# A change to a kernel

A Trainium2 kernel in raw Bass. Each change is traced through the code before it is run; then its result is given, and at the end why.

## The inputs

From the reference program:

~~~python
kernel_name = 'mk_gnn_preln_d4_gnn_r16_9c8155'
~~~

The reference program's inputs, by name, type and shape:

~~~text
x: float32 [3125, 64]
src: int32 [100000]
dst: int32 [100000]
edge_attr_64: float32 [100000, 64]
L0_gnn_W: float32 [8, 64, 64]
L0_gnn_a: float32 [8, 128, 1]
L0_gnn_merge_kernel: float32 [512, 64]
L1_gnn_w1_l: float32 [64, 64]
L1_gnn_b1: float32 [64]
L1_gnn_w1_r: float32 [64, 64]
L1_gnn_w2_l: float32 [64, 64]
L1_gnn_b2: float32 [64]
L1_gnn_w2_r: float32 [64, 64]
L2_gnn_W: float32 [64, 128]
L2_gnn_b: float32 [64]
L3_gnn_W_att: float32 [64, 512]
L3_gnn_att_src: float32 [8, 64]
L3_gnn_att_dst: float32 [8, 64]
L3_gnn_bias_att: float32 [64]
L3_gnn_W1: float32 [64, 128]
L3_gnn_b1: float32 [128]
L3_gnn_W2: float32 [128, 64]
L3_gnn_b2: float32 [64]
L3_gnn_ln1_g: float32 [64]
L3_gnn_ln1_b: float32 [64]
L3_gnn_ln2_g: float32 [64]
L3_gnn_ln2_b: float32 [64]
~~~

## The kernel

This version passes the check below. Parts that the changes do not touch are left out, as marked.

~~~python
import math
from contextlib import ExitStack
import concourse.bass as bass
from concourse import mybir
from concourse.bass import OrderedEngineSet
F32 = mybir.dt.float32
BF16 = mybir.dt.bfloat16
F16 = mybir.dt.float16
I32 = mybir.dt.int32
ALU = mybir.AluOpType
ACT = mybir.ActivationFunctionType
AX = mybir.AxisListType
N, E, F, H = 3125, 100000, 64, 8
P = 125
W = N // P
# ... lines 16 to 31 stand in the diff
EARLY = 2
# ... lines 33 to 39 stand in the diff
TB = (TILES + TILE - 1) // TILE
RING = 12
PACK = 16
FIELD = 8
BLK = 128
J = 16
NW = W * BLK // J
STEPS3 = TILES + NW - 1
KJ = -(-STEPS3 // PACK) * PACK
STEPS = 4
BLOCKS = [(0, 7), (7, 6), (13, 6), (19, 6)]
WIDEST = 7
PAIR = 2
IN_BANK = 4
# ... lines 54 to 56 left out
PART = 64
NP = -(-TILES // PART)
# ... lines 59 to 65 left out
        self.eng, self.sem, self.n = eng, sem, 0
# ... lines 67 to 70 left out
def rounds(nc, eng, step, load, steps, u):
    last = steps // u - 1
    def one_round(q):
        if load:
            values = load(q)
            for j in range(u):
                step(q, j, values[j])
        else:
            for j in range(u):
                step(q, j)
    one_round(0)
    with nc.Fori(1, last, 1, engines=OrderedEngineSet([eng.engine]), hint_back_edge=True) as q:
        one_round(q)
    one_round(last)
def early(q, j, n):
    return isinstance(q, int) and q == 0 and j < n
def over(ap, shape):
    return ap.to_broadcast(list(shape))
class SharedSems:
    def __init__(self, nc, stack, n):
        self.nc, self.used = nc, 0
        self.all = [stack.enter_context(nc.semaphore(f"shared{i}")) for i in range(n)]
        assert [x.num for x in self.all] == list(range(self.all[0].num, self.all[0].num + n))
    def reset(self):
        if self.used:
            first = self.all[0].num
            self.nc.all_engine_barrier(sems_to_clear=range(first, first + self.used))
        self.used = 0
# ... lines 99 to 101 left out
class Scope:
# ... lines 103 to 106 left out
    def sb(self, name, shape, dt=F32):
        return self.stack.enter_context(self.nc.sbuf_tensor(f"{self.tag}_{name}", shape, dt))
    def ps(self, name, shape=(128, 512)):
        return self.stack.enter_context(self.nc.psum_tensor(f"{self.tag}_{name}", list(shape), F32))
    def sem(self, name):
        return self.shared.take()
    def sems(self, name, n):
        return [self.sem(f"{name}{i}") for i in range(n)]
    def pool_dma_sems(self, name, n):
        return [self.stack.enter_context(self.nc.semaphore(f"{self.tag}_{name}{i}")) for i in range(n)]
# ... lines 117 to 121 left out
        last = v.memset(weights[:, i:i + 1], float(2 ** (FIELD + i - 1) if i else 1))
# ... lines 123 to 126 left out
class Unpack:
    def __init__(self, nc, engine, kind, words, count):
        self.nc, self.engine, self.kind, self.words, self.count, self.last = nc, engine, kind, words, count, -1
    def window(self, k):
        assert k == self.last + 1
        self.last = k
        if k % PACK == 0:
            _, values = self.nc.values_load_multi_w_load_instructions(
                self.words[0:1, k // PACK:k // PACK + 1], engines=[self.kind], min_val=0, max_val=2 ** (FIELD + PACK - 1) - 1,
                skip_runtime_bounds_check_because="pack_windows makes words of FIELD + PACK - 1 bits")
# ... lines 137 to 142 left out
    def place(self, k, window, ring):
        low, high = max(0, k - self.count + 1) // ring, min(k, TILES - 1) // ring
        if low == high:
            place = window * -1 + (k - low * ring)
        else:
            past = self.engine.snap(window * -1 + (k - high * ring))
            place = past + (past < 0) * ring
        return self.engine.snap(place).with_bounds(min_val=0, max_val=ring - 1)
# ... lines 151 to 154 left out
def layer_norm(nc, own, s, x, y, relu=True):
# ... lines 156 to 169 left out
    own(v.tensor_tensor(y, s.cen[:, :, :], over(s.var[:, :].unsqueeze(2), (P, W, F)), ALU.mult))
    if relu:
        own(v.tensor_scalar(y, y, 0.0, None, ALU.max))
def norm_root(nc, act, s, n):
    act.wait_ge(s.var_ready, n)
    nc.scalar.activation(s.root[:, :], s.var[:, :], ACT.Sqrt).then_inc(s.root_ready, 1)
def set_up(nc, m, io):
    with ExitStack() as stack:
        s = Scope(nc, stack, "setup", m.shared)
# ... lines 179 to 211 stand in the diff
            own(g.memset(m.ones[:, :], 1.0))
            own(g.affine_select(out=m.upto[:, :], in_=m.ones[:, :], compare_op=ALU.is_ge, fill=0.0,
# ... lines 214 to 220 stand in the diff
            nc.vector.tensor_copy(m.node_iota[:, :], ints[:, :])
            nc.vector.tensor_copy(m.step_iota[:, :], step_ints[:, 0:KV])
            nc.vector.tensor_copy(m.tile_iota[:, :], step_ints[:, :])
            nc.vector.tensor_copy(m.node_row[:, :], step_ints[:, 0:P])
            nc.vector.tensor_copy(m.window_iota[:, :], step_ints[:, 0:J])
            nc.vector.tensor_copy(m.code_iota[:, :].rearrange("p (b d) -> p b d", d=D),
                                  step_ints[0:P, 0:CW].rearrange("p (d b) -> p b d", d=D))
            nc.vector.tensor_copy(m.group_iota[:, :], group_ints[:, :])
# ... lines 229 to 261 stand in the diff
            own(v.scalar_tensor_tensor(mask[:, :], win[:, :], -float(P), key[:, :], ALU.mult, ALU.add))
# ... lines 263 to 276 stand in the diff
                own(v.memset(spare[:, j:KV:DEEP], float(V + j)))
            own(v.tensor_tensor(spare[:, :], spare[:, :], t.window_f[0:1, :], ALU.subtract))
# ... lines 279 to 296 stand in the diff
        tables = Tables(nc, s, m)
        count = Count(nc, s, m)
        block = stack.enter_context(nc.Block())
        tables.write(block, count)
class Count:
# ... lines 302 to 316 stand in the diff
    def uses(q, j):
# ... lines 318 to 355 stand in the diff
        def add(q, j):
            k, b = UV * q + j, j % 2
            dve.wait_ge(self.count_ready, k + 1)
            if early(q, j, 1):
                v.tensor_copy(self.sum[0][:, :, :], self.ps[0][0:P, :, 0:CW // 2]).then_inc(self.sum_ready, 1)
                return
            dve.wait_ge(self.sum_ready, k)
            if not early(q, j, DEEP):
                dve.wait_ge(self.sum_out[j % DEEP], 16 * self.uses(q, j))
            v.scalar_tensor_tensor(self.sum[j % DEEP][:, :, :], self.sum[(j - 1) % DEEP][:, :, :],
                                   m.fine.same[0:P, bass.ds(k, 1)], self.ps[b][0:P, :, 0:CW // 2],
# ... lines 367 to 378 stand in the diff
        rounds(nc, dve, step, None, KV, UV)
        add(KV // UV - 1, UV - 1)
    def act(self, act):
# ... lines 382 to 391 stand in the diff
            act.wait_ge(self.off_ready, k + 1)
            nc.scalar.activation(self.src_hot[b][:, :, :], self.off[b][:, :, :], ACT.Relu, scale=-1.0,
                                 bias=m.ones[0:P, 0:1]).then_inc(self.src_hot_ready, 1)
        rounds(nc, act, step, None, KV, UV)
    def pe(self, pe):
        nc = self.nc
        def step(q, j):
            k, b = UV * q + j, j % 2
            pe.wait_ge(self.src_hot_ready, k + 1)
            pe.wait_ge(self.hot_ready, k + 1)
            if not early(q, j, 2):
                pe.wait_ge(self.sum_ready, k - 1)
            for t in range(T):
                for c in range(2):
                    last = nc.tensor.matmul(self.ps[b][0:P, c, 0:CW // 2], self.src_hot[b][:, t, :],
                                            self.pair_hot[b][:, t, c * (CW // 2):(c + 1) * (CW // 2)],
                                            start=(t == 0), stop=(t == T - 1))
            last.then_inc(self.count_ready, 1)
        rounds(nc, pe, step, None, KV, UV)
class Tables:
    def __init__(self, nc, s, m):
        self.nc, self.s, self.m = nc, s, m
        norm_scratch(s)
        used = DEEP * CW
# ... lines 416 to 425 left out
    def write(self, block, count):
        nc, m, s = self.nc, self.m, self.s
        @block.vector
        def _(dve):
            own = Own(dve, self.own_sem)
            v = nc.vector
            layer_norm(nc, own, s, m.x[:, :, :], m.h[:, :, :])
            v.memset(s.mean[:, 0:1], 0.0).then_inc(self.h_ready, 1)
            dve.wait_ge(self.vec_ready, 1)
            v.tensor_copy(self.vec[:, :], self.ps_v[0:F, 0:2 * H]).then_inc(self.vec_copied, 1)
            dve.wait_ge(self.scores_ready, 1)
            far = self.ps_s[0:P, 0:W * H].rearrange("p (w h) -> p w h", h=H)
            own(v.tensor_scalar(m.far_past[:, :, :], far, -0.8, None, ALU.mult))
            own(v.tensor_scalar(m.far_left[:, :, :], far, -1.0, 2.0, ALU.mult, ALU.add))
            count.dve(dve)
# ... lines 441 to 470 left out
        def _(act):
            norm_root(nc, act, s, 1)
            for c in range(self.chunks):
                act.wait_ge(self.turned, c + 1)
                n = P * (min(4 * c + 4, W) - 4 * c)
                nc.scalar.activation(self.h_turned[:, 4 * c * P:4 * c * P + n], self.ps_t[c % 2][0:F, 0:n],
                                     ACT.Copy).then_inc(self.copied, 1)
            for c in range(self.chunks):
                act.wait_ge(self.rows_ready, c + 1)
                n = P * (min(4 * c + 4, W) - 4 * c)
                for a, scale in enumerate((1.0, 0.2)):
                    nc.scalar.activation(self.score_rows[:, a, 4 * c * P:4 * c * P + n], self.ps_t[c % 2][0:H, 0:n],
                                         ACT.Copy, scale=scale).then_inc(self.rows_copied, 1)
            count.act(act)
        @block.sync
        def _(sp):
            sp.wait_ge(self.rows_copied, 2 * self.chunks)
            sp.dma_start(m.score_rows.rearrange("a h n -> h a n"), self.score_rows).then_inc(self.written, 16)
            count.sp(sp)
            sp.wait_ge(self.written, 16)
def attend(nc, m, tag):
    blocks = [(p, w0, n) for p in range(0, H, PAIR) for w0, n in BLOCKS]
    steps = [(b, w) for b in range(len(blocks)) for w in range(W)]
    with ExitStack() as stack:
        s = Scope(nc, stack, tag, m.shared)
        size, used = WIDEST * P, 0
        z, near, raw, laid = [], [], [], []
        for group, n, columns in ((z, ZS, PAIR * size), (near, 2, 2 * PAIR * size), (raw, RAWS, size), (laid, 2, size)):
# ... lines 499 to 509 left out
        near_in, raw_in = s.sems("near_in", 2), s.sems("raw_in", RAWS)
        h_ready, laid_out, added, bent, raised = (s.sem(n) for n in ("h_ready", "laid_out", "added", "bent", "raised"))
        count_ready, weighed, summed, evicted = (s.sem(n) for n in ("count_ready", "weighed", "summed", "evicted"))
        blank, value_ready, value_copied = s.sem("blank"), s.sem("value_ready"), s.sem("value_copied")
        heads_ready, inv_ready, shared, gathered, kept = (
            s.sem(n) for n in ("heads_ready", "inv_ready", "shared", "gathered", "kept"))
        block = stack.enter_context(nc.Block())
# ... lines 517 to 547 left out
        def _(pool):
            g = nc.gpsimd
            g.memset(value[:, :, :], 0.0).then_inc(blank, 1)
            pool.wait_ge(blank, 1)
            g.memset(value[F:F + 1, :, F:F + 1], 1.0).then_inc(blank, 1)
            pool.wait_ge(blank, 2)
# ... lines 554 to 563 left out
            for k, (b, w) in enumerate(steps):
# ... lines 565 to 568 left out
                g.tensor_copy(laid[k % 2][:, 0:n * P].rearrange("p (b v d) -> p b v d", b=n, d=D),
                              raw[k % RAWS][:, 0:n * P].rearrange("p (v b d) -> p b v d", b=n, d=D)).then_inc(laid_out, 1)
# ... lines 571 to 574 left out
        def _(dve):
# ... lines 576 to 588 left out
            def weigh(k):
# ... lines 590 to 592 left out
                for c in range(2):
                    lo, hi = per * c * P, min(per * (c + 1), n) * P
# ... lines 595 to 622 left out
        def _(act):
# ... lines 624 to 634 left out
            def evict(b):
# ... lines 636 to 639 left out
                whole, rest = n // IN_BANK, n % IN_BANK
# ... lines 641 to 646 left out
            act.wait_ge(blank, 2)
            nc.scalar.activation(value[0:F, :, 0:F], head_ps[0:F, 0, :].rearrange("p (h f) -> p h f", h=H), ACT.Copy).then_inc(value_copied, 1)
# ... lines 649 to 657 left out
        def _(pe):
# ... lines 659 to 671 left out
            def add_up(k):
# ... lines 673 to 677 left out
                for c in range(-(-n // IN_BANK)):
                    lo, hi = c * IN_BANK * P, min((c + 1) * IN_BANK, n) * P
# ... lines 680 to 704 left out
class Counts:
    def __init__(self, nc, stack, m):
# ... lines 707 to 710 left out
        self.first, self.per = [0, n], n
        self.loads = [x for x in range(2 * n) if not n <= x < n + HELD]
# ... lines 713 to 717 left out
        arena = m.arena[0:P, :].rearrange("p (i v c) -> p i v c", i=HELD, c=CW)
        self.sb = [arena[:, i, :, :] for i in range(HELD)]
# ... lines 720 to 722 left out
    def load(self, sp, x):
        w, n = self.chunks[self.order[x]]
        b = self.buffer[x]
        for lo, hi in ((0, WIDE), (WIDE, P)):
# ... lines 727 to 729 left out
def count_sum(nc, m, tag, turn_no, with_tiles=False):
# ... lines 731 to 733 left out
    with ExitStack() as stack:
# ... lines 735 to 737 left out
        ps = [s.ps(f"ps{i}") for i in range(2)]
        turned_ps = [s.ps(f"turned_ps{i}") for i in range(2)]
        h_ready, sums_ready, sums_copied, turned, done = (
            s.sem(n) for n in ("h_ready", "sums_ready", "sums_copied", "turned", "done"))
        tiles = Tiles(nc, s, m) if with_tiles else None
        block = stack.enter_context(nc.Block())
        if tiles:
            @block.gpsimd
            def _(pool):
                tiles.gpsimd(pool)
        @block.sync
        def _(sp):
            for c, x in enumerate(order):
                if c == HELD and tiles:
                    tiles.sp(sp)
                if c >= HELD:
                    sp.wait_ge(sums_ready, c - HELD + 1)
                if x in held.loads and x >= EARLY:
                    held.load(sp, x)
        @block.vector
        def _(dve):
            nc.vector.memset(h_one[:, :, F:F + 1], 1.0)
            nc.vector.tensor_copy(h_one[:, :, 0:F], m.h[:, :, :]).then_inc(h_ready, 1)
            for c, (w, n) in enumerate(chunks):
                if c == 2 and tiles:
                    tiles.find_finish(dve)
                if c == 4 and tiles:
                    tiles.select(dve)
                if c == 6 and tiles:
                    tiles.relate(dve)
                dve.wait_ge(turned, c + 1)
                nc.vector.tensor_copy(m.acc[:, w:w + n, 0:F + 1], turned_ps[c % 2][0:P, 0:n * (F + 1)].rearrange(
                    "p (w f) -> p w f", f=F + 1)).then_inc(done, 1)
        @block.scalar
        def _(act):
            for c, (w, n) in enumerate(chunks):
                act.wait_ge(sums_ready, c + 1)
                if c >= 2:
                    act.wait_ge(turned, c - 1)
                nc.scalar.activation(sums[c % 2][:, 0:n * P], ps[c % 2][0:F + 1, 0:n * P], ACT.Copy).then_inc(sums_copied, 1)
        @block.tensor
        def _(pe):
# ... lines 780 to 789 left out
            for c, x in enumerate(order):
                w, n = chunks[c]
                counts = held.sb[held.buffer[x]]
# ... lines 793 to 807 left out
class Tiles:
# ... lines 809 to 811 left out
        self.src_f, self.key = (s.sb(n, [TILE, TB, TILE]) for n in ("src_float", "key_tiles"))
        self.bounds, self.last = s.sb("bounds", [TILE, W - 1]), s.sb("last_of_tile", [TILE, TB])
        self.flags, self.finish = s.sb("flags", [TILE, TB, W - 1]), s.sb("finish", [TILE, TB])
        self.index_i, self.index = s.sb("index_i", [TILE, TB], I32), s.sb("index", [TILE, TB])
        self.done = [s.sb(f"done{b}", [TILE, KT]) for b in range(TB)]
        self.tile_f, self.window_f = s.sb("tile_f", [TILE, KT]), s.sb("window_f", [TILE, KT])
# ... lines 818 to 820 left out
        self.ps = s.ps("tiles_ps", (128, 2, 512))
        self.cleared, self.loaded, self.step = s.sem("tiles_cleared"), s.sem("tiles_loaded"), s.sem("tiles_step")
        self.to_pe, self.from_pe = s.sem("tiles_operands"), s.sem("tiles_sums")
    def used(self, b):
# ... lines 825 to 830 left out
    def sp(self, sp):
        full = TILE * TILE * (TB - 1)
        whole = self.used(TB - 1) - 1
# ... lines 834 to 843 left out
        own = Own(dve, self.step)
        self.own = own
# ... lines 846 to 873 left out
        v, m, own = self.nc.vector, self.m, self.own
# ... lines 875 to 909 left out
        hot_ready, msg_ready, sums_ready, acc_ready, zeroed = (
            s.sem(n) for n in ("hot_ready", "msg_ready", "sums_ready", "acc_ready", "zeroed"))
# ... lines 912 to 914 left out
        block = stack.enter_context(nc.Block())
# ... lines 916 to 938 left out
        def _(pool):
            nc.gpsimd.memset(m.acc[:, :, 0:F], 0.0).then_inc(zeroed, 1)
            windows3.gpsimd(pool)
            for b in range(batches):
                if b >= RING:
                    pool.wait_ge(sums_ready, finished(b))
                for t in range(tiles_of(b)):
                    k = U * b + t
                    pool.indirect_dma_start(rows[:, b % RING, t, :], None, m.hidden_rows[:, :],
                                            bass.IndirectOffsetOnAxis(ap=m.tile_src[:, k:k + 1], axis=0)
                                            ).then_inc(rows_in[b % RING], 16)
# ... lines 950 to 1045 left out
        block = stack.enter_context(nc.Block())
        @block.vector
        def _(dve):
            own, v = Own(dve, own_sem), nc.vector
            own(v.scalar_tensor_tensor(m.gathered[:, :, :], m.gathered[:, :, :], 0.2, m.gathered[:, :, :], ALU.mult, ALU.max))
            own(v.tensor_tensor(m.x[:, :, :], m.x[:, :, :], m.gathered[:, :, :], ALU.add))
            layer_norm(nc, own, s, m.x[:, :, :], m.h[:, :, :])
        @block.scalar
        def _(act):
            norm_root(nc, act, s, 1)
        @block.sync
        def _(sp):
            for x in range(EARLY):
                m.held.load(sp, x)
# ... lines 1060 to 1069 left out
        block = stack.enter_context(nc.Block())
# ... lines 1071 to 1093 left out
        def _(pe):
            dense.pe_turn(pe, cat, 2 * F)
            dense.pe_out(pe, 2 * F, weight)
        @block.scalar
        def _(act):
            dense.act(act, 2 * F)
            if kind == "last":
                norm_root(nc, act, s, 1)
        if kind == "last":
            @block.sync
            def _(sp):
                sp.wait_ge(rows_ready, 1)
                sp.dma_start(m.hidden_rows[:, :].rearrange("(w p) c -> p w c", p=P), m.h[:, :, :]).then_inc(written, 16)
                sp.wait_ge(written, 16)
# ... lines 1108 to 1118 left out
        self.dst_i, self.key = s.sb("w3_dst", [TILE, TB, TILE], I32), s.sb("w3_key", [TILE, TB, TILE])
        self.block, self.rest = s.sb("w3_block", [TILE, TB, TILE]), s.sb("w3_rest", [TILE, TB, TILE])
# ... lines 1121 to 1123 left out
        self.bounds, self.last = s.sb("w3_bounds", [TILE, NW - 1]), s.sb("w3_last", [TILE, TB])
        self.flags, self.finish = s.sb("w3_flags", [TILE, TB, NW - 1]), s.sb("w3_finish", [TILE, TB])
        self.done = s.sb("w3_done", [TILE, TB, KJ])
        self.tile_f, self.window_f = s.sb("w3_tile_f", [TILE, KJ]), s.sb("w3_window_f", [TILE, KJ])
# ... lines 1128 to 1133 left out
        self.empty, self.place = s.sb("w3_empty", [P, W]), s.sb("w3_place", [P, W])
        self.last_i = s.sb("w3_last_i", [BLK, W], I32)
        self.blank, self.low, self.zero = s.sb("w3_blank", [TILE, 46, 2 * H]), s.sb("w3_low", [1, H]), s.sb("w3_zero", [BLK - P, R3])
        self.ps, self.small = s.ps("w3_ps", (128, 2, 512)), s.ps("w3_small")
        self.cleared, self.loaded, self.step = s.sem("w3_cleared"), s.sem("w3_loaded"), s.sem("w3_step")
        self.to_pe, self.from_pe, self.blanks = s.sem("w3_operands"), s.sem("w3_sums"), s.sem("w3_blanks")
# ... lines 1140 to 1152 left out
        whole = self.used(TB - 1) - 1
# ... lines 1154 to 1181 left out
        own = Own(dve, self.step)
        self.own = own
# ... lines 1184 to 1223 left out
        v, m, own = self.nc.vector, self.m, self.own
# ... lines 1225 to 1241 left out
        before, inside = self.small[0:P, 64:64 + W], self.small[0:P, 128:128 + W]
# ... lines 1243 to 1287 left out
        block = stack.enter_context(nc.Block())
# ... lines 1289 to 1329 left out
        def _(act):
            norm_root(nc, act, s, 1)
            for c in range(chunks):
                act.wait_ge(turned, c + 1)
                n = P * (min(4 * c + 4, W) - 4 * c)
                nc.scalar.activation(h_turned[:, 4 * c * P:4 * c * P + n], ps_t[c % 2][0:F, 0:n], ACT.Copy).then_inc(copied, 1)
        @block.sync
        def _(sp):
            sp.dma_start(m.x_rows.rearrange("(w p) f -> p w f", p=P), m.x[:, :, :]).then_inc(written, 16)
            sp.wait_ge(rows_ready, 1)
            sp.dma_start(m.table3[0:N, :].rearrange("(w p) c -> p w c", p=P), rows[:, :, :]).then_inc(written, 16)
            sp.wait_ge(values_ready, 1)
            sp.dma_start(m.node_values[:, :].rearrange("(w p) c -> p w c", p=P), m.values3[:, :, :]).then_inc(written, 16)
            sp.dma_start(m.node_loop[:, :].rearrange("(w p) h -> p w h", p=BLK), loop[:, :, :]).then_inc(written, 16)
            sp.wait_ge(written, 64)
def part_tiles(p):
    return min(PART, TILES - PART * p)
def attend3(nc, m):
    groups = -(-STEPS3 // STEPS)
    with ExitStack() as stack:
# ... lines 1350 to 1355 left out
        key, same, gate = s.sb("key", [PART, TILE]), s.sb("same", [PART, TILE + 1]), s.sb("gate", [PART, TILE + 1])
        in_first, in_last = s.sb("in_first", [PART, TILE]), s.sb("in_last", [PART, TILE])
        raw = s.sb("raw", [PART, TILE, 2 * H])
        z, top, spare = s.sb("z", [PART, H, TILE]), s.sb("top", [PART, H, TILE]), s.sb("spare", [TILE, H * TILE])
# ... lines 1360 to 1381 left out
        hot_ready, sums_ready, acc_ready = (s.sem(n) for n in ("hot_ready", "sums_ready", "acc_ready"))
        less_ready, loop_exp, loop_turned, select_ready = (s.sem(n) for n in ("less_ready", "loop_exp", "loop_turned", "select_ready"))
        rows_in, base = m.rows_in, list(m.rows_base)
        block = stack.enter_context(nc.Block())
# ... lines 1386 to 1394 left out
        def _(sp):
            def load_keys(p):
# ... lines 1397 to 1401 left out
                first = PART * TILE * p
                whole = n if p + 1 < NP else n - 1
# ... lines 1404 to 1408 left out
            def load_raw(p):
                n, first = part_tiles(p), PART * TILE * p
# ... lines 1411 to 1416 left out
            for p in range(NP):
                if p + 2 < NP:
                    load_keys(p + 2)
                n, first = part_tiles(p), PART * TILE * p
# ... lines 1421 to 1450 left out
        def _(dve):
            own, v = Own(dve, own_sem), nc.vector
            unpack, windows = Unpack(nc, nc.vector, mybir.EngineType.DVE, m.words3, NW), {}
            def prepare(p):
# ... lines 1455 to 1508 left out
                if p:
                    _, values = nc.values_load_multi_w_load_instructions(
                        m.start_step[0:1, p - 1:p], engines=[mybir.EngineType.DVE], min_val=0, max_val=KJ - 1,
                        skip_runtime_bounds_check_because="a tile's last step is under KJ - 1")
# ... lines 1513 to 1523 left out
                v.tensor_tensor(z[N_, :, :], z[N_, :, :], top[N_, :, :], ALU.subtract).then_inc(z_ready, 1)
            def build(g):
# ... lines 1526 to 1533 left out
                last.then_inc(hot_ready, 1)
# ... lines 1535 to 1549 left out
            v.tensor_copy(select[:, :, :], over(m.ident[0:H, 0:H].unsqueeze(2), (H, H, J))).then_inc(select_ready, 1)
# ... lines 1551 to 1566 left out
        def _(pe):
            def turn_far(p):
# ... lines 1569 to 1571 left out
                n, place = part_tiles(p), PART * p % RING3
# ... lines 1573 to 1597 left out
            def sums(g):
                pe.wait_ge(hot_ready, g + 1)
                if g >= 4:
                    pe.wait_ge(acc_ready, STEPS * (g - 3))
                for k in steps_of(g):
                    i, place = k - STEPS * g, unpack.place(k, unpack.window(k), RING3)
# ... lines 1604 to 1622 left out
        def _(act):
            for p in range(NP):
# ... lines 1625 to 1629 left out
                nc.scalar.activation(top_out[0:n].rearrange("p e h -> p h e"), top[0:n, :, :], ACT.Copy).then_inc(top_copied, 1)
                act.wait_ge(att_turned, p + 1)
                place = PART * p % RING3
                nc.scalar.activation(att[:, place:place + n, :].rearrange("p t h -> p h t"),
                                     att_ps[:, :].rearrange("p (h t) -> p h t", h=H)[:, :, 0:n], ACT.Copy).then_inc(att_ready, 1)
# ... lines 1635 to 1640 left out
def finish_layer3(nc, m, io, out):
    with ExitStack() as stack:
# ... lines 1643 to 1654 left out
        loaded = s.sem("loaded")
# ... lines 1656 to 1663 left out
        block = stack.enter_context(nc.Block())
# ... lines 1665 to 1670 left out
        def _(dve):
# ... lines 1672 to 1676 left out
            v.tensor_copy(spread[:, :, :], over(m.ident[0:J, 0:J].unsqueeze(1), (J, H, J))).then_inc(spread_ready, 1)
            for w in range(W):
                o, shape = w * per, (TILE, per, F)
                here, mine = m.acc[:, o:o + per, 0:F], share[w % 2][:, :, :]
                dve.wait_ge(own_spread, w + 1)
                v.tensor_tensor(mine, ps_r[w % 2][:, :].rearrange("p (i f) -> p i f", f=F),
                                over(m.loop3[:, o:o + per].unsqueeze(2), shape), ALU.mult).then_inc(share_used, 1)
                dve.wait_ge(share_used, w + 1)
                own(v.tensor_tensor(here, here, mine, ALU.add))
                v.tensor_tensor(here, here, over(inv[:, o:o + per].unsqueeze(2), shape), ALU.mult).then_inc(acc_ready, 1)
            dve.wait_ge(loaded, 112)
# ... lines 1688 to 1704 left out
        def _(pe):
# ... lines 1706 to 1726 left out
            pe.wait_ge(loaded, 112)
# ... lines 1728 to 1751 left out
        def _(act):
            for w in range(W):
                if w >= 2:
                    act.wait_ge(heads_out, w - 1)
                for a in range(2):
                    act.wait_ge(turned, 2 * w + a + 1)
                    nc.scalar.activation(turned_sb[w % 2][:, :, a * BLK // 2:(a + 1) * BLK // 2].rearrange("f h (i j) -> f i h j", j=J),
                                         ps_t[a][0:F, :].rearrange("f (i h j) -> f i h j", h=H, j=J),
                                         ACT.Copy).then_inc(copied, 1)
            act.wait_ge(loaded, 112)
            norm_root(nc, act, s, 1)
            dense1.act(act, F)
            for c in range(chunks):
                act.wait_ge(ff_psum, c + 1)
                n = P * (min(4 * c + 4, W) - 4 * c)
                nc.scalar.activation(hidden[:, 4 * c * P:4 * c * P + n], ps_t[c % 2][:, 0:n], ACT.Relu,
                                     bias=ff1_b[:, 0:1]).then_inc(ff_ready, 1)
            norm_root(nc, act, s, 2)
        @block.sync
        def _(sp):
            for w in range(W):
                sp.dma_start(own_rows[:, w * per:(w + 1) * per, :],
                             m.table3[w * P:w * P + BLK, :].rearrange("(i j) c -> j i c", j=J)[:, :, 0:F]).then_inc(own_in, 16)
            sp.dma_start(value[:, :, :], io["value3"]).then_inc(loaded, 16)
            sp.dma_start(h[:, :, :], m.table3[0:N, :].rearrange("(w p) c -> p w c", p=P)[:, :, 0:F]).then_inc(loaded, 16)
            sp.dma_start(x[:, :, :], m.x_rows.rearrange("(w p) f -> p w f", p=P)).then_inc(loaded, 16)
            sp.dma_start(vectors[:, :], io["rows"][3:9, :].rearrange("a n -> (a n)").partition_broadcast(P)).then_inc(loaded, 16)
            sp.dma_start(ff1[:, :], io["ff1"]).then_inc(loaded, 16)
            sp.dma_start(ff1_b[:, :], io["ff1_b"]).then_inc(loaded, 16)
            sp.dma_start(ff2[:, :], io["ff2"]).then_inc(loaded, 16)
            sp.wait_ge(result_ready, 1)
            sp.dma_start(out.rearrange("(w p) f -> p w f", p=P), x1[:, :, :]).then_inc(written, 16)
            sp.wait_ge(written, 16)
class Memory:
    pass
def program(nc, io, out):
    m = Memory()
    with ExitStack() as stack:
        def sb(name, shape, dt=F32):
            return stack.enter_context(nc.sbuf_tensor(name, shape, dt))
        def ints(name, shape):
            return sb(name, shape, I32)
        m.ident, m.ones, m.upto = (sb(n, [128, 128]) for n in ("ident", "ones", "upto"))
# ... lines 1795 to 1797 left out
        m.mask3, m.unmask3 = sb("mask3", [TILE, 2 * TB]), sb("unmask3", [TILE, 2 * TB])
        m.first_edge, m.first_tile = ints("first_edge", [P, W]), ints("first_tile", [PART, NP])
        m.found_index, m.values3 = ints("found_index", [NW // 2, 2, J]), sb("values3", [P, W, 2 * H])
        m.loop3 = sb("loop3", [TILE, NW])
        m.rows_in = [stack.enter_context(nc.semaphore(f"rows_in{i}")) for i in range(RING)]
        m.rows_base = [0] * RING
# ... lines 1804 to 1810 stand in the diff
        m.hidden_rows, m.node_values = dram("hidden_rows", (N, F)), dram("node_values", (N, 2 * H))
        m.node_loop, m.found_rows = dram("node_loop", (W * BLK, H)), dram("found_rows", (W * BLK,), I32)
        m.firsts, m.reference = dram("firsts", (E_PAD + N, 2 * H)), dram("reference", (E_PAD + 1, H))
        m.shared = SharedSems(nc, stack, 48)
        with ExitStack() as first:
            def first_sb(name, shape, dt=F32):
                return first.enter_context(nc.sbuf_tensor(name, shape, dt))
# ... lines 1818 to 1821 left out
            m.tile_iota, m.node_row, m.step_iota = (first_sb(n, [TILE, k]) for n, k in (
                ("tile_iota", KT), ("node_row", P), ("step_iota", KV)))
            m.sums = first_sb("sums", [P, W, F + 1])
            m.tile_rel = first.enter_context(nc.sbuf_tensor("tile_rel", [TILE, KT], F32))
            m.tile_words = first.enter_context(nc.sbuf_tensor("tile_words", [1, KT // PACK], I32))
            with ExitStack() as held:
                m.arena = held.enter_context(nc.sbuf_tensor("arena", [128, HELD * AT_ONCE * V // W * CW], F32))
                m.held = Counts(nc, held, m)
                with ExitStack() as layer0:
# ... lines 1831 to 1849 stand in the diff
                    m.gathered = layer0_sb("gathered", [P, W, F])
                    attend(nc, m, "l0")
                    finish_layer0(nc, m)
                    m.acc = m.sums
                count_sum(nc, m, "l1a", 0, with_tiles=True)
                finish_mean(nc, m, "l1a_end", m.sage1[:, :], m.rows[:, 0:F], "hidden")
                count_sum(nc, m, "l1b", 1)
                finish_mean(nc, m, "l1b_end", m.sage2[:, :], m.rows[:, F:2 * F], "last")
            tile_sum(nc, m, "l2", io["edge_attr"])
            finish_mean(nc, m, "l2_end", m.edge_w[:, :], m.rows[:, 2 * F:3 * F], "edges")
# ... lines 1860 to 1862 left out
        finish_layer3(nc, m, io, out)
def kernel(**inputs):
# ... lines 1865 to 1887 left out
    io = {}
    for name, value in arrays.items():
        arrays[name] = np.ascontiguousarray(value)
        io[name] = nc.dram_tensor(name + "_in", value.shape, mybir.dt.from_np(value.dtype), kind="ExternalInput").ap()
# ... lines 1892 to 1895 left out
~~~

## The check

Each version is built for the chip and then run in the instruction-level simulator with its race detector on. The run must end, and the outputs must be finite and agree with the reference within bounds. A version can fail by a data race, a semaphore race, a deadlock, NaN or inf, wrong values, a read of memory that it has not written, or a refusal by the build. The simulator fills memory that was never written with NaN and refuses most reads of bytes that still belong to an earlier tile.

## Change 1, to the kernel above

~~~diff
--- before.py
+++ after.py
@@ -16,16 +16,15 @@
 T = 4
 U = 8
 G = E // (P * T)
-LANES = 128
+ROWS = 100
+EACH = E // ROWS
+HALVES = EACH // (P * T)
 HF = H * F
 D = 25
 V = N // D
 KV = G + V - 1
 UV = 12
 CW = 26 * D
-C = -(-E // LANES)
-REST = E - (LANES - 1) * C
-PADS = LANES * C - E
 FAR = 1.0e30
 AT_ONCE = 2
 HELD = 4
@@ -33,7 +32,6 @@
 WIDE = 112
 BATCH = 16
 DEEP = 6
-TRAIL = DEEP - 1
 TILE = 128
 TILES = (E + TILE - 1) // TILE
 LAST = E - (TILES - 1) * TILE
@@ -179,33 +177,26 @@
         loaded, made, iota_made = s.sem("loaded"), s.sem("made"), s.sem("iota_made")
         ints = s.sb("ints", [P, P], I32)
         step_ints = s.sb("step_ints", [128, KT], I32)
-        group_ints = s.sb("group_ints", [100, 2], I32)
-        blank = s.sem("blank")
+        group_ints = s.sb("group_ints", [ROWS, HALVES], I32)
         block = stack.enter_context(nc.Block())
         @block.sync
         def _(sp):
             loads = [
                 (m.x[:, :, :], io["x"].rearrange("(w p) f -> p w f", p=P)),
-                (m.last_key[:, :], io["dst"].rearrange("(j p e) -> p j e", p=100, e=P * T)[:, :, P * T - 1]),
+                (m.dst_rows[:, :], io["dst"].rearrange("(r e) -> r e", r=ROWS)),
+                (m.src_rows[:, :], io["src"].rearrange("(r e) -> r e", r=ROWS)),
                 (m.wt0[:, :], io["wt0"]), (m.at0[:, :], io["at0"]), (m.merge[:, :, :], io["merge"]),
                 (m.wt3[:, :], io["wt3"]), (m.at3[:, :], io["at3"]),
                 (m.sage1[:, :], io["sage1"]), (m.sage2[:, :], io["sage2"]), (m.edge_w[:, :], io["edge_w"]),
                 (m.rows[:, :], io["rows"][0:3, :].rearrange("a n -> (a n)").partition_broadcast(P)),
             ]
-            sp.wait_ge(blank, 2)
-            for run, edges in ((m.src_run, io["src"]), (m.dst_run, io["dst"])):
-                for lo, hi in ((0, WIDE), (WIDE, LANES - 1)):
-                    loads.append((run[lo:hi, :], edges[lo * C:hi * C].rearrange("(p c) -> p c", c=C)))
-                loads.append((run[LANES - 1:LANES, 0:REST], edges[E - REST:E].rearrange("(p c) -> p c", p=1)))
             for out, in_ in loads:
-                sp.dma_start(out, in_, allow_slow_non_contiguous=in_.shape[0] == 100).then_inc(loaded, 16)
+                sp.dma_start(out, in_).then_inc(loaded, 16)
             sp.wait_ge(loaded, 16 * len(loads))
         @block.gpsimd
         def _(pool):
             own = Own(pool, made)
             g = nc.gpsimd
-            g.memset(m.src_run[:, :], 0).then_inc(blank, 1)
-            g.memset(m.dst_run[:, :], 0).then_inc(blank, 1)
             own(g.memset(m.ident[:, :], 0.0))
             own(g.affine_select(out=m.ident[:, :], in_=m.ident[:, :], compare_op=ALU.not_equal, fill=1.0,
                                 base=0, pattern=[[-1, 128]], channel_multiplier=1))
@@ -214,7 +205,7 @@
                                 base=0, pattern=[[1, 128]], channel_multiplier=-1))
             own(g.iota(ints[:, :], pattern=[[1, P]], base=0, channel_multiplier=0))
             own(g.iota(step_ints[:, :], pattern=[[1, KT]], base=0, channel_multiplier=0))
-            g.iota(group_ints[:, :], pattern=[[100, 2]], base=0, channel_multiplier=1).then_inc(iota_made, 1)
+            g.iota(group_ints[:, :], pattern=[[1, HALVES]], base=0, channel_multiplier=HALVES).then_inc(iota_made, 1)
         @block.vector
         def _(dve):
             dve.wait_ge(iota_made, 1)
@@ -229,33 +220,36 @@
 def order_edges(nc, m):
     with ExitStack() as stack:
         s = Scope(nc, stack, "order", m.shared)
-        finish, done = s.sb("finish", [100, 2]), s.sb("done", [100, 2, KV])
-        last_window = s.sb("last_window", [100, 2])
-        fine_flags = s.sb("fine_flags", [100, 2, V - 1])
+        finish, done = s.sb("finish", [ROWS, HALVES]), s.sb("done", [ROWS, HALVES, KV])
+        last_window = s.sb("last_window", [ROWS, HALVES])
+        fine_flags = s.sb("fine_flags", [ROWS, HALVES, V - 1])
         fine_bounds = s.sb("fine_bounds", [128, V - 1])
-        last_key = s.sb("last_key", [100, 2])
-        key, win, mask = (s.sb(n, [LANES, C]) for n in ("key", "win", "mask"))
-        whole = s.sb("whole", [LANES, C], I32)
-        code = s.sb("code", [LANES, C, 2])
-        spare = s.sb("spare", [1, KV])
-        coded, codes_written = s.sem("coded"), s.sem("codes_written")
+        last_key = s.sb("last_key", [ROWS, HALVES])
+        key, win, mask = (s.sb(n, [ROWS, EACH]) for n in ("key", "win", "mask"))
+        whole = s.sb("whole", [ROWS, EACH], I32)
+        code = s.sb("code", [ROWS, 2, HALVES, T, P])
+        pick = s.sb("pick", [ROWS, HALVES, KV])
+        spare, first = s.sb("spare", [1, KV]), s.sb("first", [P, KV])
+        code_ps = [s.ps(f"code_ps{i}") for i in range(T)]
+        coded, picked, codes_ready, codes_copied = s.sem("coded"), s.sem("picked"), s.sem("codes_ready"), s.sem("codes_copied")
         own_sem, to_pe, from_pe = s.sem("dve_step"), s.sem("operands_ready"), s.sem("sums_ready")
         ps = s.ps("sums")
+        t = m.fine
         block = stack.enter_context(nc.Block())
         @block.vector
         def _(dve):
             own = Own(dve, own_sem)
-            v, t = nc.vector, m.fine
-            own(v.tensor_copy(last_key[:, :], m.last_key[:, :]))
+            v, flat = nc.vector, code[:, :, :, :, :].rearrange("r a h t e -> r a (h t e)")
+            own(v.tensor_copy(last_key[:, :], m.dst_rows[:, :].rearrange("r (h e) -> r h e", h=HALVES)[:, :, P * T - 1]))
             own(v.tensor_scalar(fine_bounds[:, :], m.step_iota[:, 1:V], float(D), None, ALU.mult))
-            own(v.tensor_tensor(fine_flags[:, :, :], over(last_key[:, :].unsqueeze(2), (100, 2, V - 1)),
-                                over(fine_bounds[0:100, :].unsqueeze(1), (100, 2, V - 1)), ALU.is_ge))
+            own(v.tensor_tensor(fine_flags[:, :, :], over(last_key[:, :].unsqueeze(2), (ROWS, HALVES, V - 1)),
+                                over(fine_bounds[0:ROWS, :].unsqueeze(1), (ROWS, HALVES, V - 1)), ALU.is_ge))
             own(v.tensor_reduce(last_window[:, :], fine_flags[:, :, :], AX.X, ALU.add))
             own(v.tensor_tensor(finish[:, :], last_window[:, :], m.group_iota[:, :], ALU.add))
-            for j in range(2):
-                last = v.tensor_scalar(done[:, j, :], m.step_iota[0:100, :], finish[:, j:j + 1], None, ALU.is_gt)
+            for j in range(HALVES):
+                last = v.tensor_scalar(done[:, j, :], m.step_iota[0:ROWS, :], finish[:, j:j + 1], None, ALU.is_gt)
             last.then_inc(to_pe, 1)
-            own(v.tensor_copy(key[:, :], m.src_run[:, :]))
+            own(v.tensor_copy(key[:, :], m.src_rows[:, :]))
             own(v.tensor_scalar(mask[:, :], key[:, :], 1.0 / P, None, ALU.mult))
             own(v.tensor_copy(whole[:, :], mask[:, :]))
             own(v.tensor_copy(win[:, :], whole[:, :]))
@@ -263,14 +257,16 @@
             own(v.scalar_tensor_tensor(win[:, :], mask[:, :], float(P), win[:, :], ALU.is_ge, ALU.add))
             own(v.scalar_tensor_tensor(win[:, :], mask[:, :], 0.0, win[:, :], ALU.is_ge, ALU.add))
             own(v.tensor_scalar(win[:, :], win[:, :], -1.0, float(W - 1), ALU.add, ALU.min))
-            own(v.scalar_tensor_tensor(code[:, :, 0], win[:, :], float(P), key[:, :], ALU.mult, ALU.subtract))
-            own(v.tensor_copy(mask[:, :], m.dst_run[:, :]))
-            v.scalar_tensor_tensor(code[:, :, 1], mask[:, :], float(CW // D), win[:, :], ALU.mult, ALU.add).then_inc(coded, 1)
+            own(v.scalar_tensor_tensor(flat[:, 0, :], win[:, :], float(P), key[:, :], ALU.mult, ALU.subtract))
+            own(v.tensor_copy(mask[:, :], m.dst_rows[:, :]))
+            v.scalar_tensor_tensor(flat[:, 1, :], mask[:, :], float(CW // D), win[:, :], ALU.mult, ALU.add).then_inc(coded, 1)
             dve.wait_ge(from_pe, 1)
             own(v.tensor_scalar(t.group_f[:, :], ps[:, 0:KV], float(G - 1), None, ALU.min))
             own(v.tensor_tensor(t.window_f[:, :], m.step_iota[:, 0:KV], t.group_f[:, :], ALU.subtract))
-            own(v.tensor_copy(t.group[:, :], t.group_f[0:1, :]))
-            own(v.tensor_scalar(t.first[:, :], t.window_f[:, :], float(CW), None, ALU.mult))
+            for j in range(HALVES):
+                last = v.tensor_scalar(pick[:, j, :], t.group_f[0:ROWS, :], m.group_iota[:, j:j + 1], None, ALU.is_equal)
+            last.then_inc(picked, 1)
+            own(v.tensor_scalar(first[:, :], t.window_f[0:P, :], float(CW), None, ALU.mult))
             own(v.memset(t.same[:, 0:1], 0.0))
             own(v.tensor_tensor(t.same[:, 1:KV], t.window_f[:, 1:KV], t.window_f[:, 0:KV - 1], ALU.is_equal))
             for j in range(DEEP):
@@ -279,18 +275,31 @@
             own(v.tensor_tensor(spare[:, 0:KV - 1], spare[:, 0:KV - 1], t.same[0:1, 1:KV], ALU.mult))
             own(v.memset(spare[:, KV - 1:KV], 0.0))
             own(v.tensor_tensor(spare[:, :], spare[:, :], t.window_f[0:1, :], ALU.add))
-            own(v.memset(t.place[:, 0:TRAIL], 0))
-            own(v.tensor_copy(t.place[:, TRAIL:TRAIL + KV], spare[:, :]))
+            own(v.tensor_copy(t.place[:, :], spare[:, :]))
+            for i in range(T):
+                dve.wait_ge(codes_ready, T + i + 1)
+                own(v.tensor_tensor(t.pair_code[:, i, :], code_ps[i][0:P, 0:KV], first[:, :], ALU.subtract))
+        @block.scalar
+        def _(act):
+            for i in range(T):
+                act.wait_ge(codes_ready, i + 1)
+                nc.scalar.activation(t.src_code[:, i, :], code_ps[i][0:P, 0:KV], ACT.Copy).then_inc(codes_copied, 1)
         @block.tensor
         def _(pe):
             pe.wait_ge(to_pe, 1)
-            nc.tensor.matmul(ps[:, 0:KV], m.ones[0:100, :], done[:, 0, :], start=True, stop=False)
-            nc.tensor.matmul(ps[:, 0:KV], m.ones[0:100, :], done[:, 1, :], start=False, stop=True).then_inc(from_pe, 1)
-        @block.sync
-        def _(sp):
-            sp.wait_ge(coded, 1)
-            sp.dma_start(m.codes[:, :].rearrange("(p c) a -> p c a", p=LANES), code[:, :, :]).then_inc(codes_written, 16)
-            sp.wait_ge(codes_written, 16)
+            for j in range(HALVES):
+                last = nc.tensor.matmul(ps[:, 0:KV], m.ones[0:ROWS, :], done[:, j, :], start=(j == 0), stop=(j == HALVES - 1))
+            last.then_inc(from_pe, 1)
+            pe.wait_ge(coded, 1)
+            pe.wait_ge(picked, 1)
+            for a in range(2):
+                for i in range(T):
+                    if a:
+                        pe.wait_ge(codes_copied, i + 1)
+                    for j in range(HALVES):
+                        last = nc.tensor.matmul(code_ps[i][0:P, 0:KV], code[:, a, j, i, :], pick[:, j, :],
+                                                start=(j == 0), stop=(j == HALVES - 1))
+                    last.then_inc(codes_ready, 1)
 def count_and_tables(nc, m):
     with ExitStack() as stack:
         s = Scope(nc, stack, "l0tab", m.shared)
@@ -302,15 +311,13 @@
     def __init__(self, nc, s, m):
         self.nc, self.m = nc, m
         used = DEEP * CW + 3 * N
-        self.codes = [m.arena[0:P, used + 2 * T * i:used + 2 * T * (i + 1)].rearrange("p (t a) -> p t a", a=2) for i in range(DEEP)]
-        used += DEEP * 2 * T
         self.pair_hot = [s.sb(f"pair_hot{i}", [P, T, CW], BF16) for i in range(2)]
         self.src_hot = [s.sb(f"src_hot{i}", [P, T, P], BF16) for i in range(2)]
         self.off = [m.arena[0:P, used + T * P * i:used + T * P * (i + 1)].rearrange("p (t e) -> p t e", t=T) for i in range(2)]
         self.off_ready, self.src_hot_ready = s.sem("off_ready"), s.sem("src_hot_ready")
         self.sum = [m.arena[0:P, i * CW:(i + 1) * CW].rearrange("p (a c) -> p a c", a=2) for i in range(DEEP)]
         self.ps = [s.ps(f"count_ps{i}", (128, 2, 512)) for i in range(2)]
-        self.codes_in, self.sum_out = s.sems("codes_in", DEEP), s.sems("sum_out", DEEP)
+        self.sum_out = s.sems("sum_out", DEEP)
         self.hot_ready = s.sem("hot_ready")
         self.count_ready, self.sum_ready, self.go = s.sem("count_ready"), s.sem("sum_ready"), s.sem("count_go")
     @staticmethod
@@ -318,38 +325,20 @@
         return q * (UV // DEEP) + j // DEEP
     def sp(self, sp):
         nc, m = self.nc, self.m
-        def store(q, j, v):
+        def store(q, j, place):
             sp.wait_ge(self.sum_ready, UV * q + j + 1)
             sp.sem_inc(self.go, 1)
-            sp.dma_start(m.counts[bass.ds(v, 1), :, :].rearrange("v i c -> i (v c)"),
+            sp.dma_start(m.counts[bass.ds(place, 1), :, :].rearrange("v i c -> i (v c)"),
                          self.sum[j % DEEP][:, :, :].rearrange("p a c -> p (a c)")).then_inc(self.sum_out[j % DEEP], 16)
-        def step(q, j, values):
-            k = UV * q + j
-            g, place = values
-            if not early(q, j, DEEP):
-                sp.wait_ge(self.hot_ready, k - DEEP + 1)
-                sp.sem_inc(self.go, 1)
-                sp.wait_ge(self.off_ready, k - DEEP + 1)
-                sp.sem_inc(self.go, 1)
-            sp.dma_start(self.codes[j % DEEP][:, :, :],
-                         m.codes[bass.ds(g * (P * T), P * T), :].rearrange("(p t) a -> p t a", t=T)
-                         ).then_inc(self.codes_in[j % DEEP], 16)
-            if not early(q, j, TRAIL):
-                pq, pj = (q, j - TRAIL) if j >= TRAIL else (q - 1, UV + j - TRAIL)
-                store(pq, pj, place)
         def load(q):
-            groups = self.values(m.fine.group, UV * q, G)
-            return list(zip(groups, self.values(m.fine.place, UV * q, V + DEEP)))
-        rounds(nc, sp, step, load, KV, UV)
-        places = self.values(m.fine.place, KV, V + DEEP, TRAIL)
-        for j in range(UV - TRAIL, UV):
-            store(KV // UV - 1, j, places[j - UV + TRAIL])
+            return self.values(m.fine.place, UV * q, V + DEEP)
+        rounds(nc, sp, store, load, KV, UV)
         for j in range(DEEP):
             sp.wait_ge(self.sum_out[j], 16 * (KV // DEEP))
     def values(self, table, k, n, count=UV):
         _, values = self.nc.values_load_multi_w_load_instructions(
             table[0:1, bass.ds(k, count)], engines=[mybir.EngineType.SP], min_val=0, max_val=n - 1,
-            skip_runtime_bounds_check_because="order_edges counts groups and windows within their bounds")
+            skip_runtime_bounds_check_because="order_edges counts windows within their bounds")
         return values
     def dve(self, dve):
         nc, m, v = self.nc, self.m, self.nc.vector
@@ -367,12 +356,11 @@
                                    ALU.mult, ALU.add).then_inc(self.sum_ready, 1)
         def step(q, j):
             k, b = UV * q + j, j % 2
-            dve.wait_ge(self.codes_in[j % DEEP], 16 * (self.uses(q, j) + 1))
             if not early(q, j, 2):
                 dve.wait_ge(self.count_ready, k - 1)
             for t in range(T):
-                last = v.tensor_scalar(self.pair_hot[b][:, t, :], m.code_iota[:, :], m.fine.first[0:P, bass.ds(k, 1)],
-                                       self.codes[j % DEEP][:, t, 1:2], ALU.add, ALU.is_equal)
+                last = v.tensor_scalar(self.pair_hot[b][:, t, :], m.code_iota[:, :], m.fine.pair_code[:, t, bass.ds(k, 1)], None,
+                                       ALU.is_equal)
             last.then_inc(self.hot_ready, 1)
             if not early(q, j, 1):
                 add(*((q, j - 1) if j else (q - 1, UV - 1)))
@@ -382,10 +370,9 @@
         nc, m = self.nc, self.m
         def step(q, j):
             k, b = UV * q + j, j % 2
-            act.wait_ge(self.codes_in[j % DEEP], 16 * (self.uses(q, j) + 1))
             for t in range(T):
                 last = nc.scalar.activation(self.off[b][:, t, :], m.node_iota[:, :], ACT.Abs,
-                                            bias=self.codes[j % DEEP][:, t, 0:1])
+                                            bias=m.fine.src_code[:, t, bass.ds(k, 1)])
             last.then_inc(self.off_ready, 1)
             if not early(q, j, 2):
                 act.wait_ge(self.count_ready, k - 1)
@@ -1804,7 +1791,6 @@
         m.src, m.dst = io["src"], io["dst"]
         def dram(name, shape, dt=F32):
             return nc.dram_tensor(name, shape, dt, kind="Internal").ap()
-        m.codes = dram("codes", (E + PADS, 2))
         m.counts = dram("counts", (V + DEEP, P, CW))
         m.score_rows, m.table3 = dram("score_rows", (2, H, N)), dram("table3", (N + BLK - P, R3))
         m.x_rows = dram("x_rows", (N, F))
@@ -1831,19 +1817,19 @@
                     def layer0_sb(name, shape, dt=F32):
                         return layer0.enter_context(nc.sbuf_tensor(name, shape, dt))
                     m.wt0, m.at0, m.merge = layer0_sb("wt0", [F, HF]), layer0_sb("at0", [F, 2 * H]), layer0_sb("merge", [F, H, F])
-                    m.last_key = layer0_sb("last_key", [100, 2], I32)
                     m.node_iota = layer0_sb("node_iota", [P, P])
-                    m.group_iota = layer0_sb("group_iota", [100, 2])
+                    m.group_iota = layer0_sb("group_iota", [ROWS, HALVES])
                     m.far_past, m.far_left = layer0_sb("far_past", [P, W, H]), layer0_sb("far_left", [P, W, H])
                     with ExitStack() as early:
                         def early_sb(name, shape, dt=F32):
                             return early.enter_context(nc.sbuf_tensor(name, shape, dt))
-                        m.src_run, m.dst_run = early_sb("src_run", [LANES, C], I32), early_sb("dst_run", [LANES, C], I32)
+                        m.src_rows, m.dst_rows = early_sb("src_rows", [ROWS, EACH], I32), early_sb("dst_rows", [ROWS, EACH], I32)
                         m.code_iota = early_sb("code_iota", [P, CW], F16)
                         m.fine = Memory()
-                        m.fine.group_f, m.fine.window_f, m.fine.first, m.fine.same = (
-                            early_sb(f"fine_{n}", [128, KV]) for n in ("group_f", "window_f", "first", "same"))
-                        m.fine.group, m.fine.place = early_sb("fine_group", [1, KV], I32), early_sb("fine_place", [1, KV + TRAIL], I32)
+                        m.fine.group_f, m.fine.window_f, m.fine.same = (
+                            early_sb(f"fine_{n}", [128, KV]) for n in ("group_f", "window_f", "same"))
+                        m.fine.src_code, m.fine.pair_code = (early_sb(f"fine_{n}", [P, T, KV]) for n in ("src_code", "pair_code"))
+                        m.fine.place = early_sb("fine_place", [1, KV], I32)
                         set_up(nc, m, io)
                         order_edges(nc, m)
                         count_and_tables(nc, m)
~~~

### Trace

1. Diff inventory.
- Constants: LANES, C, REST, PADS and TRAIL go. ROWS=100, EACH=1000 and HALVES=1000//500=2 arrive.
- `set_up`: `last_key`, `src_run`, `dst_run`, the two zero memsets and `blank` go. `src_rows`, `dst_rows` load as [100,1000]. `group_ints` has a new pattern.
- `order_edges`: `code` becomes [100,2,2,4,125]. `pick`, `first`, four PSUM tensors `code_ps`, semaphores `picked`, `codes_ready`, `codes_copied` and a scalar block are added. The DRAM store of codes goes.
- `Count`: the arena codes ring and `codes_in` go. SP only stores. DVE and ACT take [P,1] operands from `pair_code` and `src_code` at a dynamic column.
- `program`: `m.codes` goes, `fine.first` and `fine.group` go, two [125,4,324] tables arrive, and `place` loses its TRAIL offset.

2. Group numbering. G=200, V=125, KV=324, UV=12, 27 rounds. Row r, half h holds edges 1000r+500h to +499, which is group 2r+h. The iota `pattern=[[1, HALVES]]`, `channel_multiplier=HALVES` gives 2r+h. `last_key` takes element 499 of each half, the last edge of that group. `done` is summed over rows and both halves, so the sum still counts all 200 groups. The numbering closes.

3. Loading. Each row is 4000 contiguous bytes and the 100x1000 view covers exactly 100000 edges, so nothing is padding and the old memsets and `blank` waits have no remaining purpose. `sp.wait_ge(loaded, 16 * len(loads))` waits for the total of all loads, so no load can be missing when it passes. All DVE reads of the two tables are in the later block of `order_edges`.

4. Code contents. `flat[:, 0, :]` is win*125 - src, the negated local source, -124 to 0. `flat[:, 1, :]` is dst*26 + win, at most about 81250, exact in fp32. Flat order (h t e) puts edge 500h+125t+e at `code[r, a, h, t, e]`. The old layout gave partition p edges 4p to 4p+3; the new one gives partition e edges 125t+e. Does this permutation matter? Both src and pair tables use the same (e,t), and the count matmul sums over e and t, so it does not.

5. Gather by matmul. `code[:, a, j, i, :]` is K=100, M=125; `pick[:, j, :]` is K=100, N=324; the output `code_ps[i][0:P, 0:KV]` is 1296 bytes, inside one 2 KiB bank. `pick` is 1 where `group_f` equals 2r+j, so across two halves exactly one row contributes for each step. `group_f` is clipped at 199, so the last step selects a real group. Is precision enough for 81250? The operands are F32, and each sum has one nonzero product; no narrow dtype is introduced. The Trainium skill describes accumulation in FP32.

6. PSUM flags and banks. Five one-bank tensors are used (four `code_ps`, one `ps`), under eight. Each pair has `start` on j=0 and not on j=1; the groups are not interleaved within a bank, which fits the Trainium skill's PSUM page on zero regions, where a first matmul clears the whole bank's bits for its quadrants.

7. Semaphores in `order_edges`.
- PE: to_pe, then from_pe, then coded and picked. DVE raises to_pe, then coded, waits from_pe, raises picked. No cycle.
- a=0 raises codes_ready to 1..4. ACT waits i+1 and copies bank i, raising codes_copied to i+1. PE for a=1 waits `codes_copied, i + 1` before rewriting bank i, so ACT's read and PE's write of the bank do not overlap.
- a=1 raises codes_ready to 5..8. DVE waits T+i+1: i=0 needs 5, i=3 needs 8. The matmuls complete in program order, as the Trainium skill's TensorE page says, so 5 means bank 0's second group is finished. ACT is past bank 0 by then.
- `last.then_inc(picked, 1)` covers both picks, since DVE is a FIFO and the second completes last. `group_f` went through `own` earlier.

8. DVE finishing operations. `first` is written through `own` before use and is [125,324], window*650. `pair_code` = dst*26+win - window*650, which lies in 0..649 exactly when dst falls in the 25-node window. One PSUM input and one SBUF input: legal. ACT reads PSUM and writes SBUF fp32: legal.

9. Count on DVE. Formerly code_iota+first was compared with the code; now code_iota is compared with code-first. code_iota is F16 up to 649, exact. The scalar is an fp32 [P,1] pointer, with `bass.ds(k, 1)` used as `m.fine.same` already is on that engine. `pair_hot[b]` at k waits count_ready k-1, so matmuls of k-2 are done. The dropped `codes_in` wait protected only the ring.

10. Count on ACT. The bias is `src_code[:, t, bass.ds(k, 1)]`, with q the loop value of ACT's own Fori, as in its waits. The Trainium skill's ScalarE page allows per-partition pointer bias; a register-held column for it is not ruled on. `off[b]` at k is written after Relu k-2 was followed by the wait for off_ready k, the completion of Abs k-1, which a FIFO engine starts later. Then Relu k waits off_ready k+1. Closed.

11. SP trips. First: k=0 waits sum_ready 1 and stores slot 0 at place[0]. Middle q=10, j=7: k=127, waits 128, slot 1. Last q=26, j=11: k=323, waits 324, slot 5. The old code stored k-5 with place[k], where place[5+i]=spare[i]; the new one uses place[k]=spare[k], the same value. `add` at slot reuse waits 16*(2q+j//6): at k=127, 16*21=336, and slot 1 was stored at k=1,7,...,121, 21 times. Final wait 16*54: each slot is used 54 times. The last add is called after `rounds`, so SP's last wait is met. Is a spare DRAM row rewritten unordered? Row V+j%6 is reused at k+6, whose add waits for store k. Closed.

12. Arena. Count's `off` begins at 3900+9375=13275 and ends at 14275 of 26000 floats. Removing the ring only moves it down, still beyond the reserved 3N.

13. Space in `order_edges`. Old order scratch had about 24.2 KB; the new one is finish/last_window/last_key 24, done 2592, flags 992, bounds 496, key/win/mask 12000, whole 4000, code 8000, pick 2592, spare 1296, first 1296: 33288 bytes. The early set is 8000+1300+3888+10368+1296=24852. The arena is 104000. Together 162140, leaving about 50,700 of about 212,800 for the rest. Known remaining tensors, with shapes inferred for those left out, come to about 45 KB. Declarations at 1795-1797 and 1818-1821 are left out, so the total cannot be completed; printed lines show no overflow, but the margin is perhaps only a few KiB.

14. Weighing. No printed line gives a race, a stuck wait or a wrong index. The riskiest new access is PE's second use of each `code_ps` bank, closed by `pe.wait_ge(codes_copied, i + 1)` and DVE's `T + i + 1`. The residual risks are SBUF space and the dynamic bias operand. The forecast is a pass.

Verdict before the run: it passes the check (chance of passing: 82 in 100).

### Result

The version passed the check. It also gave the right result on a Trainium2 chip.

## Why change 1 passed

A near version failed with a semaphore race:

~~~text
SemaphoreRace: DVE (I-190) increments semaphore 115:shared3 from 4 to 5 and is not ordered after PE (I-226)'s wait for it >= 2, which can be met by Activation (I-202) (incremented it to 2) and also by this update: on hardware the wait may pass after either.
~~~

From that version to this one:

~~~diff
--- before.py
+++ after.py
@@ -279,5 +279,5 @@
             for i in range(T):
                 dve.wait_ge(codes_ready, T + i + 1)
-                v.tensor_tensor(t.pair_code[:, i, :], code_ps[i][0:P, 0:KV], first[:, :], ALU.subtract).then_inc(codes_copied, 1)
+                own(v.tensor_tensor(t.pair_code[:, i, :], code_ps[i][0:P, 0:KV], first[:, :], ALU.subtract))
         @block.scalar
         def _(act):
~~~

The easiest place to break is PE's second use of the `code_ps` banks. For a=1 PE waits `pe.wait_ge(codes_copied, i + 1)` before rewriting bank i, and that count means "ACT has copied banks 0 to i" only if every increment from another engine is ordered after that wait or after the ACT increments it counts. ACT does so through `.then_inc(codes_copied, 1)`, in bank order. In this version DVE's subtraction goes through `own(...)`, on `own_sem`, so all four counts come from ACT.

The near version ended that subtraction with `.then_inc(codes_copied, 1)`. DVE needs only `codes_ready` of `T + 1` = 5 for its first subtraction, and PE gives 5 after waiting for `codes_copied` of 1. So DVE's first increment could stand in for ACT's copy of bank 1, and PE could overwrite that bank too early. The message says this: DVE's update from 4 to 5 is not ordered after PE's wait for >= 2, which Activation's increment to 2 or DVE's update can meet. `codes_copied` is the fourth semaphore taken in this scope, which likely makes it `shared3`. The rule, that an increment which a wait does not count must be ordered after that wait or after the increments it counts, is what the message reports as broken.

Each bank's two groups follow one another, and the SP store indices and slot waits match.

The trace in hindsight. The forecast was right. Step 7 decided it: it followed PE's wait to ACT's copy, bank by bank, but did not state that no other engine raises `codes_copied`, which is the exact point the near version breaks. Step 13's "about 45 KB" was inferred from left-out declarations, so the space verdict was a guess; the result settles that the kernel fits. It also settles step 10's doubt, the bias column held in a register: the build took it and the chip gave the right result. The meaning of `own` likewise rests on left-out lines.

To carry over. When one semaphore guards reuse of a PSUM bank by a running count, check that any increment from an engine other than the one whose reads it counts is ordered after each wait that does not count it, or after the increments which that wait counts.
